# A change to a kernel

A Trainium2 kernel in raw Bass. Each change is traced through the code before it is run; then its result is given, and at the end why.

## The inputs

From the reference program:

~~~python
kernel_name = 'mk_seq_preln_d1_jaxref_r8_865fb7'
~~~

The reference program's inputs, by name, type and shape:

~~~text
L0_attn_hidden_states: float32 [8, 256, 256]
L0_attn_wq: float32 [2048, 256]
L0_attn_wk: float32 [512, 256]
L0_attn_wv: float32 [512, 256]
L0_attn_wo: float32 [256, 2048]
L0_attn_wq_s: float32 [2048, 256]
L0_attn_wk_s: float32 [512, 256]
L0_attn_wv_s: float32 [512, 256]
L0_attn_wo_s: float32 [256, 2048]
L0_ffn_gate_kernel: float32 [256, 8]
L0_ffn_w0_kernel: float32 [8, 256, 512]
L0_ffn_w1_kernel: float32 [8, 256, 512]
L0_ffn_wo_kernel: float32 [8, 512, 256]
~~~

## The kernel

This version passes the check below. Parts that the changes do not touch are left out, as marked.

~~~python
from contextlib import ExitStack
import numpy as np
import concourse.bass as bass
import concourse.mybir as mybir
F32 = mybir.dt.float32
F32R = mybir.dt.float32r
BF16 = mybir.dt.bfloat16
I32 = mybir.dt.int32
U32 = mybir.dt.uint32
ALU = mybir.AluOpType
ACT = mybir.ActivationFunctionType
AX = mybir.AxisListType
P = 128
BATCH, SEQ, EMB = 8, 256, 256
HEADS, KV_HEADS, HD = 32, 8, 64
GROUP = HEADS // KV_HEADS
KT = EMB // P
TT = SEQ // P
TILES = BATCH * TT
TOKENS = BATCH * SEQ
QK = (GROUP + 1) * HD
GW = QK + HD
PAIRS = GROUP // 2
THETA = 500000.0
EPS = 1e-5
MASKED = -1e30
STACK = GROUP * P + 3 * HD
EXPERTS, MLP = 8, 512
MT = MLP // P
BLOCKS = TOKENS * 2 // P + EXPERTS - 1
ROWS = BLOCKS * P
RSQRT_MAGIC = 1597463007.0
SILU = ACT.Silu
def shape_constants():
    inv = (np.float32(1.0) / np.power(np.float32(THETA), np.arange(0, HD, 2, dtype=np.float32) / np.float32(HD))).astype(np.float32)
    ang = np.arange(SEQ, dtype=np.float32)[:, None] * inv[None, :]
    cos, sin = np.cos(ang).astype(np.float32), np.sin(ang).astype(np.float32)
    cos2 = np.concatenate([cos, cos], 1).reshape(TT, P, HD).transpose(1, 0, 2)
    sin2 = np.concatenate([-sin, sin], 1).reshape(TT, P, HD).transpose(1, 0, 2)
    q, k = np.arange(P)[:, None], np.arange(P)[None, :]
    mask = np.concatenate([np.zeros((P, P)), np.where(k > q, MASKED, 0.0)], 1).astype(np.float32)
    ident = np.eye(P, dtype=np.float32)
    before = (q < k).astype(np.float32)
    ones = np.ones((P, P), np.float32)
    attn = np.concatenate([cos2.reshape(P, -1), sin2.reshape(P, -1), mask, ident], 1)
    rev = np.tile(EXPERTS - np.arange(EXPERTS, dtype=np.float32), TILES)
    steps = np.tile(P * np.arange(TILES, dtype=np.float32), EXPERTS)
    starts = np.repeat(P * np.arange(BLOCKS + 1, dtype=np.float32), EXPERTS)
    route = np.concatenate([before, ones, np.tile(np.concatenate([rev, steps, starts]), (P, 1))], 1)
    return np.ascontiguousarray(attn, np.float32), np.ascontiguousarray(route, np.float32)
def attention(nc, ctx, t, x_all, debug=None):
    def sb(name, shape, dt=F32):
        return ctx.enter_context(nc.sbuf_tensor(name, shape, dt))
    def sem(name):
        return ctx.enter_context(nc.semaphore(name))
# ... lines 56 to 59 left out
    ident = tables[:, 2 * TT * HD + 2 * P:2 * TT * HD + 3 * P]
    w_raw = sb("w_raw", [P, 2, KT * GW])
    wo_raw = sb("wo_raw", [P, 2, PAIRS * EMB])
    w_hi = sb("w_hi", [P, KT, KV_HEADS * GW], F32R)
    w_lo = sb("w_lo", [P, KT, KV_HEADS * GW], F32R)
    wo_hi = sb("wo_hi", [P, HEADS // 2 * EMB], F32R)
    wo_lo = sb("wo_lo", [P, HEADS // 2 * EMB], F32R)
# ... lines 67 to 70 left out
    xn = sb("xn", [P, TT, EMB])
# ... lines 72 to 92 left out
    def bank(name):
        return ctx.enter_context(nc.psum_tensor(name, [P, 512], F32))
# ... lines 95 to 102 left out
    w_in = [sem("w_in0"), sem("w_in1")]
    w_split = sem("w_split")
    w_hi_done = sem("w_hi_done")
    wo_in = [sem("wo_in0"), sem("wo_in1")]
    wo_hi_done = sem("wo_hi_done")
    wo_split = sem("wo_split")
    zeroed = sem("zeroed")
    step = sem("step")
    dve_passed = sem("dve_passed")
    pool_passed = sem("pool_passed")
    xn_done = sem("xn_done")
    xT_ps = sem("xT_ps")
# ... lines 115 to 138 left out
    o_lo_done = sem("o_lo_done")
    y_ps = sem("y_ps")
    y_added = sem("y_added")
    WO = PAIRS * EMB
    TURNS = BATCH * KV_HEADS
    def past(n, k):
        return not isinstance(n, int) or n >= k
    def turns(eng, turn):
        def pair(b, i, prepare, last):
            turn(b * KV_HEADS + i * 2, 0, i * 2, b, prepare, False)
            turn(b * KV_HEADS + i * 2 + 1, 1, i * 2 + 1, b, False, last)
        def rounds(b, last_batch):
            with eng.Fori(0, KV_HEADS // 2 - 1) as i:
                pair(b, i, False, False)
            pair(b, KV_HEADS // 2 - 1, not last_batch, last_batch)
# ... lines 154 to 160 left out
    block = ctx.enter_context(nc.Block())
    @block.sync
    def _(sp):
        sp.dma_start(tables[:, :], t["attn_consts"]).then_inc(consts_in, 16)
        x_dram = t["x"].rearrange("b (t p) e -> p (b t) e", p=P)
        sp.dma_start(x_all[:, 0:TT, :], x_dram[:, 0:TT, :]).then_inc(x_first_in, 16)
        for g in range(KV_HEADS):
            if g >= 2:
                sp.wait_ge(w_split, g - 1)
            sp.dma_start(w_raw[:, g % 2, :], t["w_qkv"][:, g, :]).then_inc(w_in[g % 2], 16)
            if g == 1:
                sp.dma_start(x_all[:, TT:TILES, :], x_dram[:, TT:TILES, :]).then_inc(x_rest_in, 16)
            if g >= 2:
                sp.wait_ge(wo_split, g - 1)
            sp.dma_start(wo_raw[:, g % 2, :], t["wo"][:, g * WO:(g + 1) * WO]).then_inc(wo_in[g % 2], 16)
    @block.tensor
    def _(pe):
        def x_transposes(first_tile):
            for tt in range(TT):
                pe.wait_ge(xn_done, first_tile + tt + 1)
                for k in range(KT):
                    mm = nc.tensor.transpose(work[tt][:, k * P:(k + 1) * P], xn[:, tt, k * P:(k + 1) * P], ident)
                mm.then_inc(xT_ps, 1)
        def project(m, parity, g, tt):
            ps = work[(tt + parity) % 2]
# ... lines 186 to 244 left out
        def output(n, g_out):
            pe.wait_ge(o_lo_done, n - 1)
            pe.wait_ge(y_added, n - 1)
            for tt in range(TT):
                i = 0
                for pair in range(PAIRS):
                    for o, w in ((oT_hi, wo_hi), (oT_lo, wo_hi), (oT_hi, wo_lo)):
                        mm = nc.tensor.matmul(y_bank[:, tt * EMB:(tt + 1) * EMB], o[:, pair, tt * P:(tt + 1) * P],
                                              w[:, bass.ds((g_out * PAIRS + pair) * EMB, EMB)],
                                              start=(i == 0), stop=(i == 3 * PAIRS - 1))
                        i += 1
            mm.then_inc(y_ps, 1)
        def turn(n, parity, g, b, prepare, last):
            m, odd = n + 1, 1 - parity
            g_next = (g + 1) % KV_HEADS
            pe.wait_ge(qT_done, n * 2 + 2)
            pe.wait_ge(kT_done, n + 1)
            scores(n, 0)
            if past(n, 1):
                prob_transposes(n - 1, 2)
            if not last:
                if isinstance(b, int) and b == 0 and not (isinstance(g, int) and g == KV_HEADS - 1):
                    pe.wait_ge(w_split, g + 2)
                if isinstance(g, int) and g == KV_HEADS - 1:
                    pe.wait_ge(xT_hi_done, b * TT + 2 * TT)
                    pe.wait_ge(xT_lo_done, b * TT + 2 * TT)
                project(m, odd, g_next, 0)
            scores(n, 1)
            if past(n, 1):
                prob_transposes(n - 1, 3)
            if not last:
                project(m, odd, g_next, 1)
            if past(n, 2):
                if isinstance(b, int) and b == 0:
                    pe.wait_ge(wo_split, g - 1)
                output(n, (g + KV_HEADS - 2) % KV_HEADS)
            scores(n, 2)
            if past(n, 1):
                if isinstance(n, int) and n == 1:
                    pe.wait_ge(zeroed, 1)
                values(n, odd, 0)
            scores(n, 3)
            if not last:
                q_transposes(m, odd, 0)
            prob_transposes(n, 0)
            if not last:
                q_transposes(m, odd, 1)
                k_transposes(m, odd)
            if past(n, 1):
                values(n, odd, 1)
            prob_transposes(n, 1)
            if prepare:
                pe.wait_ge(qT_done, m * 2 + 2)
                pe.wait_ge(kT_done, m + 1)
                x_transposes(b * TT + TT)
            if isinstance(n, int) and n == KV_HEADS - 1:
                pe.wait_ge(wo_split, KV_HEADS)
# ... lines 302 to 319 left out
    def _(act):
# ... lines 321 to 324 left out
        def split_stack(m, tt, first=False):
# ... lines 326 to 330 left out
        def copy_qT(m, parity, tt):
            act.wait_ge(qT_ps, m * 2 + tt + 1)
            nc.scalar.copy(qT[:, tt, :], work[(tt + parity) % 2][:, :]).then_inc(qT_done, 1)
        def copy_kT(m, parity):
            act.wait_ge(kT_ps, m + 1)
            nc.scalar.copy(kT[:, :, :], work[parity][:, :].rearrange("p (f q) -> p f q", f=2)).then_inc(kT_done, 1)
        def exponentials(n, h):
            s = h % 2
            act.wait_ge(s_read, n * GROUP + h + 3)
            act.wait_ge(probs_done, n * GROUP + h + 1)
            nc.scalar.activation(exps[:, s, 0:P], masked[:, s, 0:P], ACT.Exp, bias=neg_max[:, s, 0:1], scale=-1.0,
                                 accum_out=sums[:, s, 0:1])
            nc.scalar.activation(exps[:, s, P:3 * P], masked[:, s, P:3 * P], ACT.Exp, bias=neg_max[:, s, 1:2],
                                 scale=-1.0, accum_out=sums[:, s, 1:2]).then_inc(exp_done, 1)
        def probs_hi(n, h):
            act.wait_ge(pT_ps, n * GROUP + h + 5)
            nc.scalar.copy(pT_hi[:, h, :], p_bank[h % 2][:, 0:3 * P]).then_inc(pT_hi_done, 1)
        def out_hi(n):
            act.wait_ge(o_ps, n)
            nc.scalar.copy(oT_hi[:, :, :], o_bank[:, :].rearrange("p (pair q) -> p pair q", pair=PAIRS)).then_inc(o_hi_done, 1)
        def split_w(p, g):
            act.wait_ge(w_in[p], g * 8 - p * 8 + 16)
            nc.scalar.copy(w_hi[:, :, bass.ds(g * GW, GW)],
                           w_raw[:, p, :].rearrange("p (k n) -> p k n", k=KT)).then_inc(w_hi_done, 1)
        def split_wo(p, g):
            act.wait_ge(wo_in[p], g * 8 - p * 8 + 16)
            nc.scalar.copy(wo_hi[:, bass.ds(g * WO, WO)], wo_raw[:, p, :]).then_inc(wo_hi_done, 1)
        def turn(n, parity, g, b, prepare, last):
            m, odd = n + 1, 1 - parity
            exponentials(n, 0)
            if past(n, 1):
                probs_hi(n - 1, 2)
                probs_hi(n - 1, 3)
            if not last:
                split_stack(m, 0)
            exponentials(n, 1)
            if not last:
                split_stack(m, 1)
            exponentials(n, 2)
            if not last:
                copy_qT(m, odd, 0)
            exponentials(n, 3)
            probs_hi(n, 0)
            if not last:
                copy_qT(m, odd, 1)
                copy_kT(m, odd)
            if isinstance(b, int) and b == 0:
                if not prepare and not (isinstance(g, int) and g >= KV_HEADS - 2):
                    split_w(parity, g + 2)
                split_wo(parity, g)
            if past(n, 1):
                out_hi(n)
            probs_hi(n, 1)
            if prepare:
                x_hi(b * TT + TT, 0)
                x_hi(b * TT + TT + 1, 1)
# ... lines 387 to 401 left out
    def _(dve):
        chain = [0]
        def wait_own(ins):
            chain[0] += 1
            ins.then_inc(step, 1)
            dve.wait_ge(step, chain[0])
        def normalise(tile, tt, first=False):
# ... lines 409 to 418 left out
        def rope(m, parity, tt, first=False):
# ... lines 420 to 441 left out
        def maxima(n, h):
            s = h % 2
            dve.wait_ge(consts_in, 16)
            dve.wait_ge(s_ps, n * GROUP + h + 1)
            dve.wait_ge(exp_done, n * GROUP + h + 1)
            dve.sem_inc(dve_passed, 1)
            nc.vector.tensor_tensor_reduce(masked[:, s, 0:P], s_bank[s][:, 0:P], mask[:, P:2 * P], -(HD ** -0.5), 3e38,
                                           ALU.add, ALU.min, neg_max[:, s, 0:1])
            nc.vector.tensor_tensor_reduce(masked[:, s, P:3 * P], s_bank[s][:, SEQ:2 * SEQ], mask[:, 0:2 * P],
                                           -(HD ** -0.5), 3e38, ALU.add, ALU.min, neg_max[:, s, 1:2]).then_inc(s_read, 1)
# ... lines 452 to 459 left out
        def out_lo(n):
            dve.wait_ge(o_hi_done, n)
            nc.vector.tensor_tensor(oT_lo[:, :, :], o_bank[:, :].rearrange("p (pair q) -> p pair q", pair=PAIRS),
                                    oT_hi[:, :, :].bitcast(F32), ALU.subtract).then_inc(o_lo_done, 1)
        def add_out(n, b):
            dve.wait_ge(y_ps, n - 1)
            dve.wait_ge(y_added, n - 1)
            xs = x_all[:, bass.ds(b * TT, TT), :]
            nc.vector.tensor_tensor(xs, xs, y_bank[:, :].rearrange("p (t e) -> p t e", t=TT), ALU.add).then_inc(y_added, 1)
        def split_w(p, g):
            dve.wait_ge(w_hi_done, g + 1)
            nc.vector.tensor_tensor(w_lo[:, :, bass.ds(g * GW, GW)], w_raw[:, p, :].rearrange("p (k n) -> p k n", k=KT),
                                    w_hi[:, :, bass.ds(g * GW, GW)].bitcast(F32), ALU.subtract).then_inc(w_split, 1)
        def split_wo(p, g):
            dve.wait_ge(wo_hi_done, g + 1)
            nc.vector.tensor_tensor(wo_lo[:, bass.ds(g * WO, WO)], wo_raw[:, p, :],
                                    wo_hi[:, bass.ds(g * WO, WO)].bitcast(F32), ALU.subtract).then_inc(wo_split, 1)
        def turn(n, parity, g, b, prepare, last):
            m, odd = n + 1, 1 - parity
            maxima(n, 0)
            if not last:
                rope(m, odd, 0)
            if past(n, 1):
                probs_lo(n - 1, 2)
            inverses(n, 0)
            maxima(n, 1)
            if not last:
                rope(m, odd, 1)
                stack_low(m, 0)
            if past(n, 1):
                probs_lo(n - 1, 3)
            inverses(n, 1)
            maxima(n, 2)
            if not last:
                stack_low(m, 1)
            maxima(n, 3)
            if past(n, 2):
                add_out(n, b + (g + KV_HEADS - 2) // KV_HEADS - 1)
            inverses(n, 2)
            if prepare:
                normalise(b * TT + TT, 0)
                normalise(b * TT + TT + 1, 1)
            inverses(n, 3)
            probs_lo(n, 0)
            if isinstance(b, int) and b == 0:
                if not prepare and not (isinstance(g, int) and g >= KV_HEADS - 2):
                    split_w(parity, g + 2)
                split_wo(parity, g)
            if past(n, 1):
                out_lo(n)
            probs_lo(n, 1)
            if isinstance(n, int) and n == 0:
                dve.wait_ge(x_rest_in, 16)
                layernorm_stats(TT, TILES)
            if prepare:
                x_lo(b * TT + TT, 0)
                x_lo(b * TT + TT + 1, 1)
# ... lines 517 to 554 left out
    def _(pool):
        def rotate(m, tt, first=False):
            pool.wait_ge(rope_parts, m * 2 + tt + 1)
            if not first:
                pool.wait_ge(stack_hi, m * 2 + tt - 1)
                pool.wait_ge(stack_lo, m * 2 + tt - 1)
            nc.gpsimd.tensor_tensor(rotated[:, tt, :], by_cos[:, tt, :], by_sin[:, tt, :], ALU.add).then_inc(rope_done, 1)
        def divide(n, h):
            s = h % 2
            pool.wait_ge(inv_done, n * GROUP + h + 1)
            pool.wait_ge(pT_ps, n * GROUP + h + 1)
            pool.sem_inc(pool_passed, 1)
            nc.gpsimd.tensor_scalar(probs[:, h, 0:P], exps[:, s, 0:P], inv_sums[:, s, 0:1], 1.0, ALU.mult, ALU.mult)
            nc.gpsimd.tensor_scalar(probs[:, h, P:3 * P], exps[:, s, P:3 * P], inv_sums[:, s, 1:2], 1.0,
                                    ALU.mult, ALU.mult).then_inc(probs_done, 1)
        def split_v(m, parity):
            hi, lo = v_hi[:, parity, :, HD:2 * HD], v_lo[:, parity, :, HD:2 * HD]
            pool.wait_ge(v_read, m * 2 + 2)
            pool.sem_inc(pool_passed, 1)
            nc.gpsimd.tensor_copy(hi, v_raw[:, :, :]).then_inc(v_hi_done, 1)
            pool.wait_ge(v_hi_done, m + 1)
            nc.gpsimd.tensor_tensor(lo, v_raw[:, :, :], hi.bitcast(F32), ALU.subtract).then_inc(v_done, 1)
        def turn(n, parity, g, b, prepare, last):
            m = n + 1
            if past(n, 2):
                pool.wait_ge(o_ps, n - 1)
            split_v(n, parity)
            if not last:
                rotate(m, 0)
            divide(n, 0)
            if not last:
                rotate(m, 1)
            for h in range(1, GROUP):
                divide(n, h)
        pool.sem_inc(probs_done, 2)
        pool.sem_inc(pT_ps, GROUP)
        for z in (v_hi[:, :, :, :], v_lo[:, :, :, :]):
            ins = nc.gpsimd.memset(z.bitcast(F32), 0.0)
        ins.then_inc(zeroed, 1)
        pool.wait_ge(zeroed, 1)
        rotate(0, 0, True)
        rotate(0, 1, True)
        turns(pool, turn)
def route(nc, ctx, t, x_all, r):
    def sb(name, shape, dt=F32):
        return ctx.enter_context(nc.sbuf_tensor(name, shape, dt))
    def sem(name):
        return ctx.enter_context(nc.semaphore(name))
    TE = TILES * EXPERTS
    consts = sb("route_tables", [P, 2 * P + TE + TILES * EXPERTS + (BLOCKS + 1) * EXPERTS])
    before, ones = consts[:, 0:P], consts[:, P:2 * P]
    rev = consts[:, 2 * P:2 * P + TE].rearrange("p (t e) -> p t e", e=EXPERTS)
    steps = consts[:, 2 * P + TE:2 * P + 2 * TE].rearrange("p (e t) -> p e t", e=EXPERTS)
    starts = consts[:, 2 * P + 2 * TE:].rearrange("p (b e) -> p b e", e=EXPERTS)
    ident = sb("route_ident", [P, P])
    gate = sb("gate_in", [P, KT, EXPERTS])
    zeros = sb("zeros", [P, EMB])
    stats = sb("stats2", [P, TILES, 6])
    moments = sb("moments2", [P, TILES, 2])
    rstd = sb("rstd2", [P, TILES])
    newton = sb("newton2", [P, 2, TILES])
    xn = sb("xn2", [P, TILES, EMB])
# ... lines 617 to 631 left out
    row = sb("row", [P, 2, TILES])
    later = sb("later", [P, BLOCKS + 1, EXPERTS])
    owner = sb("owner", [P, BLOCKS + 1])
    tr_bank = [ctx.enter_context(nc.psum_tensor(f"tr{i}", [P, 512], F32)) for i in range(2)]
    logit_bank = ctx.enter_context(nc.psum_tensor("logit_bank", [P, 512], F32))
    rank_bank = ctx.enter_context(nc.psum_tensor("rank_bank", [P, 512], F32))
    consts_in = sem("route_consts_in")
    zero_set = sem("zero_set")
    cleared = sem("cleared")
    step = sem("route_step")
    xn_done = sem("xn2_done")
    xT_ps = sem("xT2_ps")
# ... lines 644 to 646 left out
    ranks_ps = sem("ranks_ps")
    gap_done = sem("gap_done")
    exp_done = sem("gap_exp_done")
    rows_done = sem("rows_done")
    scattered = sem("scattered")
    block = ctx.enter_context(nc.Block())
    @block.sync
    def _(sp):
        sp.dma_start(consts[:, :], t["route_consts"]).then_inc(consts_in, 16)
        sp.dma_start(ident[:, :], t["attn_consts"][:, 2 * TT * HD + 2 * P:]).then_inc(consts_in, 16)
        sp.dma_start(gate[:, :, :], t["gate"].rearrange("p (k e) -> p k e", k=KT)).then_inc(consts_in, 16)
        sp.wait_ge(zero_set, 1)
        src = zeros[:, :].rearrange("p (o e) -> p o e", o=1).to_broadcast([P, BLOCKS, EMB])
        sp.dma_start(t["x_sorted"].rearrange("(b p) e -> p b e", p=P), src).then_inc(cleared, 16)
        sp.wait_ge(cleared, 16)
    @block.gpsimd
    def _(pool):
        nc.gpsimd.memset(zeros[:, :], 0.0).then_inc(zero_set, 1)
        pool.wait_ge(cleared, 16)
        pool.wait_ge(rows_done, 1)
        for tile in range(TILES):
            for c in range(2):
                pool.indirect_dma_start(
                    out=t["x_sorted"], out_offset=bass.IndirectOffsetOnAxis(ap=r["rows"][:, c, tile:tile + 1], axis=0),
                    in_=xn[:, tile, :], in_offset=None).then_inc(scattered, 16)
        pool.wait_ge(scattered, 16 * 2 * TILES)
    @block.tensor
    def _(pe):
        def transposes(i):
            pe.wait_ge(xn_done, i + 1)
            if i >= 2:
                pe.wait_ge(xT_done, i - 1)
            for k in range(KT):
                mm = nc.tensor.transpose(tr_bank[i % 2][:, k * P:(k + 1) * P], xn[:, i, k * P:(k + 1) * P], ident[:, :])
            mm.then_inc(xT_ps, 1)
        def gate_logits(i):
            pe.wait_ge(xT_done, i + 1)
            for k in range(KT):
                mm = nc.tensor.matmul(logit_bank[:, i * EXPERTS:(i + 1) * EXPERTS], xT[:, i % 2, k * P:(k + 1) * P],
                                      gate[:, k, :], start=(k == 0), stop=(k == KT - 1))
            mm.then_inc(logits_ps, 1)
        pe.wait_ge(consts_in, 48)
        for i in range(TILES + 1):
            if i < TILES:
                transposes(i)
            if i >= 1:
                gate_logits(i - 1)
        pe.wait_ge(both_done, 1)
        m = both[:, :, :].rearrange("p t e -> p (t e)")
        nc.tensor.matmul(rank_bank[:, 0:TE], before, m, start=True, stop=True)
        nc.tensor.matmul(rank_bank[:, TE:2 * TE], ones, m, start=True, stop=True).then_inc(ranks_ps, 1)
    @block.scalar
    def _(act):
        for i in range(TILES):
            act.wait_ge(xT_ps, i + 1)
            if i >= 2:
                act.wait_ge(logits_ps, i - 1)
            nc.scalar.copy(xT[:, i % 2, :], tr_bank[i % 2][:, 0:KT * P]).then_inc(xT_done, 1)
        act.wait_ge(gap_done, 1)
        nc.scalar.activation(gap[:, :], gap[:, :], ACT.Exp).then_inc(exp_done, 1)
    @block.vector
    def _(dve):
        chain = [0]
        def wait_own(ins):
            chain[0] += 1
            ins.then_inc(step, 1)
            dve.wait_ge(step, chain[0])
        for i in range(TILES):
            ins = nc.vector.bn_stats(stats[:, i, :], x_all[:, i, :])
# ... lines 716 to 719 left out
        v, y, w = newton[:, 0, :], rstd[:, :], newton[:, 1, :]
        wait_own(nc.vector.tensor_scalar(v, moments[:, :, 1], EPS, None, ALU.add))
        wait_own(nc.vector.tensor_scalar(w.bitcast(I32), v.bitcast(I32), 1, None, ALU.logical_shift_right))
        wait_own(nc.vector.tensor_scalar(y.bitcast(I32), w.bitcast(I32), -1.0, RSQRT_MAGIC, ALU.mult, ALU.add))
# ... lines 724 to 731 left out
        def over_experts(a):
            return a.rearrange("p (t o) -> p t o", o=1).to_broadcast([P, TILES, EXPERTS])
# ... lines 734 to 765 left out
        for e in range(EXPERTS):
            wait_own(nc.vector.tensor_tensor(first_block[:, e + 1:e + 2], first_block[:, e:e + 1], blocks[:, e:e + 1], ALU.add))
        wait_own(nc.vector.tensor_scalar(first_block[:, :], first_block[:, :], float(P), None, ALU.mult))
        earlier = counts[:, 1 - side, :, :]
        wait_own(nc.vector.tensor_tensor(earlier, counts[:, side, :, :], total, ALU.subtract))
        firsts = first_block[:, 0:EXPERTS].rearrange("p (o e) -> p o e", o=1).to_broadcast([P, TILES, EXPERTS])
        wait_own(nc.vector.tensor_tensor(place[:, :, :], earlier, firsts, ALU.add))
        wait_own(nc.vector.tensor_tensor(place[:, :, :], place[:, :, :],
                                         rank_bank[:, 0:TE].rearrange("p (t e) -> p t e", e=EXPERTS), ALU.add))
        for c in range(2):
            wait_own(nc.vector.tensor_tensor(chosen[:, :, :], hot[c][:, :, :], place[:, :, :], ALU.mult))
            wait_own(nc.vector.tensor_reduce(row[:, c, :], chosen[:, :, :], AX.X, ALU.add))
        nc.vector.tensor_copy(r["rows"][:, :, :], row[:, :, :]).then_inc(rows_done, 1)
        bounds = first_block[:, 0:EXPERTS].rearrange("p (o e) -> p o e", o=1).to_broadcast([P, BLOCKS + 1, EXPERTS])
        wait_own(nc.vector.tensor_tensor(later[:, :, :], starts, bounds, ALU.is_ge))
        wait_own(nc.vector.tensor_reduce(owner[:, :], later[:, :, :], AX.X, ALU.add))
        wait_own(nc.vector.tensor_scalar(r["owners"][:, :], owner[:, :], -1.0, None, ALU.add))
def experts(nc, ctx, t, x_all, r):
    def sb(name, shape, dt=F32):
        return ctx.enter_context(nc.sbuf_tensor(name, shape, dt))
    def sem(name):
        return ctx.enter_context(nc.semaphore(name))
    WI, WO = 2 * KT * MLP, MT * EMB
    w_in = sb("w_in_all", [P, EXPERTS * WI])
    w_out = sb("w_out_all", [P, EXPERTS * WO])
    ident = sb("experts_ident", [P, P])
    xs = sb("xs", [P, 2, EMB])
    xT = sb("xsT", [P, 2, KT * P])
# ... lines 794 to 797 left out
    ya = sb("ya", [P, 2, TILES, EMB])
    def bank(name):
        return ctx.enter_context(nc.psum_tensor(name, [P, 512], F32))
    tx, h0, h1, tg, yb = bank("tx"), bank("h0"), bank("h1"), bank("tg"), bank("yb")
    weights_in = sem("weights_in")
    xs_in = [sem("xs_in0"), sem("xs_in1")]
    xT_ps = sem("xsT_ps")
    xT_done = sem("xsT_done")
# ... lines 806 to 811 left out
    yb_ps = sem("yb_ps")
    y_done = sem("y_done")
    y_out = [sem("y_out0"), sem("y_out1")]
    gathered = [sem(f"gathered{i}") for i in range(TILES)]
    weighed = sem("weighed")
    summed = sem("summed")
    stored = sem("stored")
    block = ctx.enter_context(nc.Block())
    x_sorted = t["x_sorted"].rearrange("(b p) e -> b p e", p=P)
    y_sorted = t["y_sorted"].rearrange("(b p) e -> b p e", p=P)
    @block.sync
    def _(sp):
        def load(j, p):
            sp.dma_start(xs[:, p, :], x_sorted[bass.ds(j, 1), :, :].rearrange("o p e -> (o p) e")).then_inc(xs_in[p], 16)
        load(0, 0)
        sp.dma_start(ident[:, :], t["attn_consts"][:, 2 * TT * HD + 2 * P:]).then_inc(weights_in, 16)
        for e in range(EXPERTS):
            sp.dma_start(w_in[:, e * WI:(e + 1) * WI], t["w_in"][:, e * WI:(e + 1) * WI]).then_inc(weights_in, 16)
        sp.dma_start(w_out[:, :], t["w_out"]).then_inc(weights_in, 16)
        load(1, 1)
        with sp.Fori(0, (BLOCKS - 3) // 2) as i:
            sp.wait_ge(xT_ps, i * 2 + 1)
            load(i * 2 + 2, 0)
            sp.wait_ge(xT_ps, i * 2 + 2)
            load(i * 2 + 3, 1)
        sp.wait_ge(xT_ps, BLOCKS - 2)
        load(BLOCKS - 1, 0)
        for i in range(TILES):
            sp.wait_ge(summed, i + 1)
            sp.dma_start(t["out"].rearrange("b (t p) e -> (b t) p e", p=P)[i], x_all[:, i, :]).then_inc(stored, 16)
        sp.wait_ge(stored, 16 * TILES)
    @block.tensor
    def _(pe):
        def x_transposes(j, p, first=False):
            pe.wait_ge(xs_in[p], (j - p) * 8 + 16)
            if not first:
                pe.wait_ge(xT_done, j)
            for k in range(KT):
                mm = nc.tensor.transpose(tx[:, k * P:(k + 1) * P], xs[:, p, k * P:(k + 1) * P], ident[:, :])
            mm.then_inc(xT_ps, 1)
        def hidden(j, p, expert, which):
            ps, done = ((h0, h0_ps), (h1, h1_ps))[which]
            for k in range(KT):
                mm = nc.tensor.matmul(ps[:, :], xT[:, p, k * P:(k + 1) * P],
                                      w_in[:, bass.ds(expert * WI + (which * KT + k) * MLP, MLP)],
                                      start=(k == 0), stop=(k == KT - 1))
            mm.then_inc(done, 1)
        def g_transposes(j):
            pe.wait_ge(gated_done, j + 1)
            for k in range(MT):
                mm = nc.tensor.transpose(tg[:, k * P:(k + 1) * P], gated[:, k * P:(k + 1) * P], ident[:, :])
            mm.then_inc(gT_ps, 1)
        def output(j, expert, first=False):
            pe.wait_ge(gT_done, j + 1)
            if not first:
                pe.wait_ge(y_done, j)
            for k in range(MT):
                mm = nc.tensor.matmul(yb[:, 0:EMB], gT[:, k * P:(k + 1) * P], w_out[:, bass.ds(expert * WO + k * EMB, EMB)],
                                      start=(k == 0), stop=(k == MT - 1))
            mm.then_inc(yb_ps, 1)
        def owner(j):
            return pe.value_load(r["owners"][0:1, bass.ds(j, 1)], min_val=0, max_val=EXPERTS - 1)
        def turn(j, p, last=False):
            expert, last_expert = owner(j), owner(j - 1)
            pe.wait_ge(xT_done, j + 1)
            pe.wait_ge(gated_done, j)
            hidden(j, p, expert, 0)
            g_transposes(j - 1)
            hidden(j, p, expert, 1)
            if not last:
                x_transposes(j + 1, 1 - p)
            output(j - 1, last_expert)
        pe.wait_ge(weights_in, 16 * (EXPERTS + 2))
        x_transposes(0, 0, True)
        expert = owner(0)
        pe.wait_ge(xT_done, 1)
        hidden(0, 0, expert, 0)
        hidden(0, 0, expert, 1)
        x_transposes(1, 1)
        with pe.Fori(0, (BLOCKS - 3) // 2) as i:
            turn(i * 2 + 1, 1)
            turn(i * 2 + 2, 0)
        turn(BLOCKS - 2, 1)
        turn(BLOCKS - 1, 0, last=True)
        g_transposes(BLOCKS - 1)
        output(BLOCKS - 1, owner(BLOCKS - 1))
    @block.scalar
    def _(act):
        def x_copy(j, p):
            act.wait_ge(xT_ps, j + 1)
            nc.scalar.copy(xT[:, p, :], tx[:, 0:KT * P]).then_inc(xT_done, 1)
        def silu(j):
            act.wait_ge(h0_ps, j + 1)
            nc.scalar.activation(act_h[:, :], h0[:, :], SILU).then_inc(silu_done, 1)
        def g_copy(j):
            act.wait_ge(gT_ps, j + 1)
            nc.scalar.copy(gT[:, :], tg[:, :]).then_inc(gT_done, 1)
        def turn(j, p, last=False):
            act.wait_ge(gated_done, j)
            silu(j)
            g_copy(j - 1)
            if not last:
                x_copy(j + 1, 1 - p)
        x_copy(0, 0)
        silu(0)
        x_copy(1, 1)
        with act.Fori(0, (BLOCKS - 3) // 2) as i:
            turn(i * 2 + 1, 1)
            turn(i * 2 + 2, 0)
        turn(BLOCKS - 2, 1)
        turn(BLOCKS - 1, 0, last=True)
        g_copy(BLOCKS - 1)
    @block.vector
    def _(dve):
        def gate_rows(j, first=False):
            dve.wait_ge(silu_done, j + 1)
            dve.wait_ge(h1_ps, j + 1)
            if not first:
                dve.wait_ge(gT_ps, j)
            nc.vector.tensor_tensor(gated[:, :], h1[:, :], act_h[:, :], ALU.mult).then_inc(gated_done, 1)
        def y_copy(j, p, fresh=False):
            dve.wait_ge(yb_ps, j + 1)
            if not fresh:
                dve.wait_ge(y_out[p], (j - p) * 8)
            nc.vector.tensor_copy(y[:, p, :], yb[:, 0:EMB]).then_inc(y_done, 1)
        gate_rows(0, True)
        gate_rows(1)
        y_copy(0, 0, True)
        gate_rows(2)
        y_copy(1, 1, True)
        with dve.Fori(0, (BLOCKS - 3) // 2) as i:
            gate_rows(i * 2 + 3)
            y_copy(i * 2 + 2, 0)
            gate_rows(i * 2 + 4)
            y_copy(i * 2 + 3, 1)
        y_copy(BLOCKS - 1, 0)
        for i in range(TILES):
            xt = x_all[:, i, :]
            dve.wait_ge(gathered[i], 32)
            nc.vector.scalar_tensor_tensor(out=xt, in0=ya[:, 0, i, :], scalar=r["weights"][:, 0, i:i + 1], in1=xt,
                                           op0=ALU.mult, op1=ALU.add).then_inc(weighed, 1)
            dve.wait_ge(weighed, i + 1)
            nc.vector.scalar_tensor_tensor(out=xt, in0=ya[:, 1, i, :], scalar=r["weights"][:, 1, i:i + 1], in1=xt,
                                           op0=ALU.mult, op1=ALU.add).then_inc(summed, 1)
    @block.gpsimd
    def _(pool):
        def store(j, p):
            pool.wait_ge(y_done, j + 1)
            pool.dma_start(y_sorted[bass.ds(j, 1), :, :].rearrange("o p e -> (o p) e"), y[:, p, :]).then_inc(y_out[p], 16)
        store(0, 0)
        with pool.Fori(0, (BLOCKS - 1) // 2) as i:
            store(i * 2 + 1, 1)
            store(i * 2 + 2, 0)
        pool.wait_ge(y_out[0], 16 * ((BLOCKS + 1) // 2))
        pool.wait_ge(y_out[1], 16 * (BLOCKS // 2))
        for i in range(TILES):
            for c in range(2):
                pool.indirect_dma_start(
                    out=ya[:, c, i, :], out_offset=None, in_=t["y_sorted"],
                    in_offset=bass.IndirectOffsetOnAxis(ap=r["rows"][:, c, i:i + 1], axis=0)).then_inc(gathered[i], 16)
def program(nc, t):
    t = dict(t)
    t["x_sorted"] = nc.dram_tensor("x_sorted", [ROWS, EMB], F32).ap()
    t["y_sorted"] = nc.dram_tensor("y_sorted", [ROWS, EMB], F32).ap()
    with ExitStack() as outer:
        x_all = outer.enter_context(nc.sbuf_tensor("x_all", [P, TILES, EMB], F32))
        r = {
            "rows": outer.enter_context(nc.sbuf_tensor("rows", [P, 2, TILES], U32)),
            "weights": outer.enter_context(nc.sbuf_tensor("weights", [P, 2, TILES], F32)),
            "owners": outer.enter_context(nc.sbuf_tensor("owners", [P, BLOCKS + 1], I32)),
        }
        with ExitStack() as ctx:
            attention(nc, ctx, t, x_all)
        with ExitStack() as ctx:
            route(nc, ctx, t, x_all, r)
        with ExitStack() as ctx:
            experts(nc, ctx, t, x_all, r)
def laid_out(x, wq, wk, wv, wo, gate, w0, w1, w2):
    wqT = wq.T.reshape(KT, P, KV_HEADS, GROUP * HD)
    wkT = wk.T.reshape(KT, P, KV_HEADS, HD)
# ... lines 992 to 994 left out
    attn, route = shape_constants()
# ... lines 996 to 1002 left out
def kernel(L0_attn_hidden_states, L0_attn_wq, L0_attn_wk, L0_attn_wv, L0_attn_wo, L0_attn_wq_s, L0_attn_wk_s,
# ... lines 1004 to 1010 left out
    t = {name: nc.dram_tensor(name, a.shape, mybir.dt.from_np(a.dtype), kind="ExternalInput").ap()
         for name, a in arrays.items()}
    t["out"] = nc.dram_tensor("out", (BATCH, SEQ, EMB), F32, kind="ExternalOutput").ap()
# ... lines 1014 to 1016 left out
~~~

## The check

Each version is built for the chip and then run in the instruction-level simulator with its race detector on. The run must end, and the outputs must be finite and agree with the reference within bounds. A version can fail by a data race, a semaphore race, a deadlock, NaN or inf, wrong values, a read of memory that it has not written, or a refusal by the build. The simulator fills memory that was never written with NaN and refuses most reads of bytes that still belong to an earlier tile.

## Change 1, to the kernel above

~~~diff
--- before.py
+++ after.py
@@ -28,9 +28,10 @@
 EXPERTS, MLP = 8, 512
 MT = MLP // P
 BLOCKS = TOKENS * 2 // P + EXPERTS - 1
-ROWS = BLOCKS * P
+PAIRS_ALL = 2 * TOKENS
 RSQRT_MAGIC = 1597463007.0
 SILU = ACT.Silu
+WI, WO = 2 * KT * MLP, MT * EMB
 def shape_constants():
     inv = (np.float32(1.0) / np.power(np.float32(THETA), np.arange(0, HD, 2, dtype=np.float32) / np.float32(HD))).astype(np.float32)
     ang = np.arange(SEQ, dtype=np.float32)[:, None] * inv[None, :]
@@ -46,9 +47,12 @@
     rev = np.tile(EXPERTS - np.arange(EXPERTS, dtype=np.float32), TILES)
     steps = np.tile(P * np.arange(TILES, dtype=np.float32), EXPERTS)
     starts = np.repeat(P * np.arange(BLOCKS + 1, dtype=np.float32), EXPERTS)
-    route = np.concatenate([before, ones, np.tile(np.concatenate([rev, steps, starts]), (P, 1))], 1)
+    lanes = np.arange(P, dtype=np.float32)
+    codes = (P + P * np.arange(2 * TILES, dtype=np.float32))[None, :] + lanes[:, None]
+    route = np.concatenate([before, ones, np.tile(np.concatenate([rev, steps, starts]), (P, 1)),
+                            np.tile(lanes, (P, 1)), codes, lanes[:, None]], 1)
     return np.ascontiguousarray(attn, np.float32), np.ascontiguousarray(route, np.float32)
-def attention(nc, ctx, t, x_all, debug=None):
+def attention(nc, ctx, t, x_all, r=None):
     def sb(name, shape, dt=F32):
         return ctx.enter_context(nc.sbuf_tensor(name, shape, dt))
     def sem(name):
@@ -139,7 +143,7 @@
     o_lo_done = sem("o_lo_done")
     y_ps = sem("y_ps")
     y_added = sem("y_added")
-    WO = PAIRS * EMB
+    GO = PAIRS * EMB
     TURNS = BATCH * KV_HEADS
     def past(n, k):
         return not isinstance(n, int) or n >= k
@@ -172,7 +176,9 @@
                 sp.dma_start(x_all[:, TT:TILES, :], x_dram[:, TT:TILES, :]).then_inc(x_rest_in, 16)
             if g >= 2:
                 sp.wait_ge(wo_split, g - 1)
-            sp.dma_start(wo_raw[:, g % 2, :], t["wo"][:, g * WO:(g + 1) * WO]).then_inc(wo_in[g % 2], 16)
+            sp.dma_start(wo_raw[:, g % 2, :], t["wo"][:, g * GO:(g + 1) * GO]).then_inc(wo_in[g % 2], 16)
+        if r is not None:
+            sp.dma_start(r["w_out"][:, :], t["w_out"]).then_inc(r["weights_in"], 16)
     @block.tensor
     def _(pe):
         def x_transposes(first_tile):
@@ -354,7 +360,7 @@
                            w_raw[:, p, :].rearrange("p (k n) -> p k n", k=KT)).then_inc(w_hi_done, 1)
         def split_wo(p, g):
             act.wait_ge(wo_in[p], g * 8 - p * 8 + 16)
-            nc.scalar.copy(wo_hi[:, bass.ds(g * WO, WO)], wo_raw[:, p, :]).then_inc(wo_hi_done, 1)
+            nc.scalar.copy(wo_hi[:, bass.ds(g * GO, GO)], wo_raw[:, p, :]).then_inc(wo_hi_done, 1)
         def turn(n, parity, g, b, prepare, last):
             m, odd = n + 1, 1 - parity
             exponentials(n, 0)
@@ -472,8 +478,8 @@
                                     w_hi[:, :, bass.ds(g * GW, GW)].bitcast(F32), ALU.subtract).then_inc(w_split, 1)
         def split_wo(p, g):
             dve.wait_ge(wo_hi_done, g + 1)
-            nc.vector.tensor_tensor(wo_lo[:, bass.ds(g * WO, WO)], wo_raw[:, p, :],
-                                    wo_hi[:, bass.ds(g * WO, WO)].bitcast(F32), ALU.subtract).then_inc(wo_split, 1)
+            nc.vector.tensor_tensor(wo_lo[:, bass.ds(g * GO, GO)], wo_raw[:, p, :],
+                                    wo_hi[:, bass.ds(g * GO, GO)].bitcast(F32), ALU.subtract).then_inc(wo_split, 1)
         def turn(n, parity, g, b, prepare, last):
             m, odd = n + 1, 1 - parity
             maxima(n, 0)
@@ -601,14 +607,15 @@
     def sem(name):
         return ctx.enter_context(nc.semaphore(name))
     TE = TILES * EXPERTS
-    consts = sb("route_tables", [P, 2 * P + TE + TILES * EXPERTS + (BLOCKS + 1) * EXPERTS])
+    at = 2 * P + 2 * TE + (BLOCKS + 1) * EXPERTS
+    consts = sb("route_tables", [P, at + P + 2 * TILES + 1])
     before, ones = consts[:, 0:P], consts[:, P:2 * P]
     rev = consts[:, 2 * P:2 * P + TE].rearrange("p (t e) -> p t e", e=EXPERTS)
     steps = consts[:, 2 * P + TE:2 * P + 2 * TE].rearrange("p (e t) -> p e t", e=EXPERTS)
-    starts = consts[:, 2 * P + 2 * TE:].rearrange("p (b e) -> p b e", e=EXPERTS)
+    starts = consts[:, 2 * P + 2 * TE:at].rearrange("p (b e) -> p b e", e=EXPERTS)
+    lanes, codes, lane = consts[:, at:at + P], consts[:, at + P:at + P + 2 * TILES], consts[:, at + P + 2 * TILES:]
     ident = sb("route_ident", [P, P])
     gate = sb("gate_in", [P, KT, EXPERTS])
-    zeros = sb("zeros", [P, EMB])
     stats = sb("stats2", [P, TILES, 6])
     moments = sb("moments2", [P, TILES, 2])
     rstd = sb("rstd2", [P, TILES])
@@ -632,12 +639,18 @@
     row = sb("row", [P, 2, TILES])
     later = sb("later", [P, BLOCKS + 1, EXPERTS])
     owner = sb("owner", [P, BLOCKS + 1])
+    rows = sb("rows", [P, 2 * TILES], I32)
+    row_part = sb("row_part", [P, 2, 2 * TILES], I32)
+    row_block = sb("row_block", [P, 2 * TILES])
+    row_lane = sb("row_lane", [P, 2 * TILES])
+    lane_hot = sb("lane_hot", [P, 2 * TILES, P])
+    block_hot = sb("block_hot", [P, 2 * TILES, BLOCKS])
+    pair_of = sb("pair_of", [P, 2, BLOCKS])
     tr_bank = [ctx.enter_context(nc.psum_tensor(f"tr{i}", [P, 512], F32)) for i in range(2)]
     logit_bank = ctx.enter_context(nc.psum_tensor("logit_bank", [P, 512], F32))
     rank_bank = ctx.enter_context(nc.psum_tensor("rank_bank", [P, 512], F32))
+    pair_bank = ctx.enter_context(nc.psum_tensor("pair_bank", [P, 512], F32))
     consts_in = sem("route_consts_in")
-    zero_set = sem("zero_set")
-    cleared = sem("cleared")
     step = sem("route_step")
     xn_done = sem("xn2_done")
     xT_ps = sem("xT2_ps")
@@ -647,29 +660,18 @@
     ranks_ps = sem("ranks_ps")
     gap_done = sem("gap_done")
     exp_done = sem("gap_exp_done")
-    rows_done = sem("rows_done")
-    scattered = sem("scattered")
+    block_hot_done = sem("block_hot_done")
+    lane_hot_done = sem("lane_hot_done")
+    pairs_ps = sem("pairs_ps")
+    xn_out = sem("xn_out")
     block = ctx.enter_context(nc.Block())
     @block.sync
     def _(sp):
         sp.dma_start(consts[:, :], t["route_consts"]).then_inc(consts_in, 16)
         sp.dma_start(ident[:, :], t["attn_consts"][:, 2 * TT * HD + 2 * P:]).then_inc(consts_in, 16)
         sp.dma_start(gate[:, :, :], t["gate"].rearrange("p (k e) -> p k e", k=KT)).then_inc(consts_in, 16)
-        sp.wait_ge(zero_set, 1)
-        src = zeros[:, :].rearrange("p (o e) -> p o e", o=1).to_broadcast([P, BLOCKS, EMB])
-        sp.dma_start(t["x_sorted"].rearrange("(b p) e -> p b e", p=P), src).then_inc(cleared, 16)
-        sp.wait_ge(cleared, 16)
-    @block.gpsimd
-    def _(pool):
-        nc.gpsimd.memset(zeros[:, :], 0.0).then_inc(zero_set, 1)
-        pool.wait_ge(cleared, 16)
-        pool.wait_ge(rows_done, 1)
-        for tile in range(TILES):
-            for c in range(2):
-                pool.indirect_dma_start(
-                    out=t["x_sorted"], out_offset=bass.IndirectOffsetOnAxis(ap=r["rows"][:, c, tile:tile + 1], axis=0),
-                    in_=xn[:, tile, :], in_offset=None).then_inc(scattered, 16)
-        pool.wait_ge(scattered, 16 * 2 * TILES)
+        for e in range(EXPERTS):
+            sp.dma_start(r["w_in"][:, e * WI:(e + 1) * WI], t["w_in"][:, e * WI:(e + 1) * WI]).then_inc(r["weights_in"], 16)
     @block.tensor
     def _(pe):
         def transposes(i):
@@ -695,6 +697,12 @@
         m = both[:, :, :].rearrange("p t e -> p (t e)")
         nc.tensor.matmul(rank_bank[:, 0:TE], before, m, start=True, stop=True)
         nc.tensor.matmul(rank_bank[:, TE:2 * TE], ones, m, start=True, stop=True).then_inc(ranks_ps, 1)
+        pe.wait_ge(block_hot_done, 1)
+        for i in range(2 * TILES):
+            pe.wait_ge(lane_hot_done, i // (TILES // 2) + 1)
+            mm = nc.tensor.matmul(pair_bank[:, 0:BLOCKS], lane_hot[:, i, :], block_hot[:, i, :],
+                                  start=(i == 0), stop=(i == 2 * TILES - 1))
+        mm.then_inc(pairs_ps, 1)
     @block.scalar
     def _(act):
         for i in range(TILES):
@@ -702,8 +710,13 @@
             if i >= 2:
                 act.wait_ge(logits_ps, i - 1)
             nc.scalar.copy(xT[:, i % 2, :], tr_bank[i % 2][:, 0:KT * P]).then_inc(xT_done, 1)
+            if i % 4 == 3:
+                act.wait_ge(xn_done, i + 1)
+                nc.scalar.dma_start(t["xn"].rearrange("(t p) e -> p t e", p=P)[:, i - 3:i + 1, :],
+                                    xn[:, i - 3:i + 1, :]).then_inc(xn_out, 16)
         act.wait_ge(gap_done, 1)
         nc.scalar.activation(gap[:, :], gap[:, :], ACT.Exp).then_inc(exp_done, 1)
+        act.wait_ge(xn_out, 16 * TILES // 4)
     @block.vector
     def _(dve):
         chain = [0]
@@ -775,19 +788,39 @@
         for c in range(2):
             wait_own(nc.vector.tensor_tensor(chosen[:, :, :], hot[c][:, :, :], place[:, :, :], ALU.mult))
             wait_own(nc.vector.tensor_reduce(row[:, c, :], chosen[:, :, :], AX.X, ALU.add))
-        nc.vector.tensor_copy(r["rows"][:, :, :], row[:, :, :]).then_inc(rows_done, 1)
+        wait_own(nc.vector.tensor_copy(rows[:, :], row[:, :, :].rearrange("p c t -> p (c t)")))
+        nc.vector.tensor_scalar(row_part[:, 0, :], rows[:, :], 7, None, ALU.logical_shift_right)
+        wait_own(nc.vector.tensor_scalar(row_part[:, 1, :], rows[:, :], P - 1, None, ALU.bitwise_and))
+        nc.vector.tensor_copy(row_block[:, :], row_part[:, 0, :])
+        wait_own(nc.vector.tensor_copy(row_lane[:, :], row_part[:, 1, :]))
+        def spread(a, n):
+            return a.rearrange("p (t o) -> p t o", o=1).to_broadcast([P, a.shape[1], n])
+        blocks_line = starts[:, 0:BLOCKS, 0].rearrange("p (o b) -> p o b", o=1).to_broadcast([P, 2 * TILES, BLOCKS])
+        wait_own(nc.vector.tensor_scalar(row_block[:, :], row_block[:, :], float(P), None, ALU.mult))
+        wait_own(nc.vector.tensor_tensor(block_hot[:, :, :], blocks_line, spread(row_block[:, :], BLOCKS), ALU.is_equal))
+        nc.vector.tensor_tensor(block_hot[:, :, :], block_hot[:, :, :], spread(codes, BLOCKS), ALU.mult).then_inc(block_hot_done, 1)
+        lanes_line = lanes.rearrange("p (o q) -> p o q", o=1).to_broadcast([P, TILES // 2, P])
+        for i in range(0, 2 * TILES, TILES // 2):
+            nc.vector.tensor_tensor(lane_hot[:, i:i + TILES // 2, :], lanes_line, spread(row_lane[:, i:i + TILES // 2], P),
+                                    ALU.is_equal).then_inc(lane_hot_done, 1)
         bounds = first_block[:, 0:EXPERTS].rearrange("p (o e) -> p o e", o=1).to_broadcast([P, BLOCKS + 1, EXPERTS])
         wait_own(nc.vector.tensor_tensor(later[:, :, :], starts, bounds, ALU.is_ge))
         wait_own(nc.vector.tensor_reduce(owner[:, :], later[:, :, :], AX.X, ALU.add))
-        wait_own(nc.vector.tensor_scalar(r["owners"][:, :], owner[:, :], -1.0, None, ALU.add))
+        nc.vector.tensor_scalar(r["owners"][:, :], owner[:, :], -1.0, None, ALU.add)
+        dve.wait_ge(pairs_ps, 1)
+        wait_own(nc.vector.tensor_scalar(pair_of[:, 0, :], pair_bank[:, 0:BLOCKS], lane, None, ALU.max))
+        nc.vector.tensor_copy(r["to_pair"][:, :], pair_of[:, 0, :])
+        wait_own(nc.vector.tensor_scalar(pair_of[:, 1, :], pair_of[:, 0, :], float(TOKENS - P), None, ALU.add))
+        wait_own(nc.vector.tensor_copy(r["from_token"][:, :], pair_of[:, 1, :]))
+        wait_own(nc.vector.tensor_scalar(r["from_token"][:, :], r["from_token"][:, :], TOKENS - 1, None, ALU.bitwise_and))
 def experts(nc, ctx, t, x_all, r):
     def sb(name, shape, dt=F32):
         return ctx.enter_context(nc.sbuf_tensor(name, shape, dt))
     def sem(name):
         return ctx.enter_context(nc.semaphore(name))
-    WI, WO = 2 * KT * MLP, MT * EMB
-    w_in = sb("w_in_all", [P, EXPERTS * WI])
-    w_out = sb("w_out_all", [P, EXPERTS * WO])
+    w_in, w_out, weights_in = r["w_in"], r["w_out"], r["weights_in"]
+    from_now = sb("from_now", [P, 2], U32)
+    to_now = sb("to_now", [P, 2], U32)
     ident = sb("experts_ident", [P, P])
     xs = sb("xs", [P, 2, EMB])
     xT = sb("xsT", [P, 2, KT * P])
@@ -799,7 +832,7 @@
     def bank(name):
         return ctx.enter_context(nc.psum_tensor(name, [P, 512], F32))
     tx, h0, h1, tg, yb = bank("tx"), bank("h0"), bank("h1"), bank("tg"), bank("yb")
-    weights_in = sem("weights_in")
+    ident_in = sem("experts_ident_in")
     xs_in = [sem("xs_in0"), sem("xs_in1")]
     xT_ps = sem("xsT_ps")
     xT_done = sem("xsT_done")
@@ -812,30 +845,25 @@
     yb_ps = sem("yb_ps")
     y_done = sem("y_done")
     y_out = [sem("y_out0"), sem("y_out1")]
-    gathered = [sem(f"gathered{i}") for i in range(TILES)]
+    pool_passed = sem("experts_pool_passed")
+    from_ready = sem("from_ready")
+    to_ready = sem("to_ready")
+    QUARTERS = 4
+    pairs_in = [sem(f"pairs_in{i}") for i in range(QUARTERS)]
     weighed = sem("weighed")
     summed = sem("summed")
     stored = sem("stored")
     block = ctx.enter_context(nc.Block())
-    x_sorted = t["x_sorted"].rearrange("(b p) e -> b p e", p=P)
-    y_sorted = t["y_sorted"].rearrange("(b p) e -> b p e", p=P)
     @block.sync
     def _(sp):
-        def load(j, p):
-            sp.dma_start(xs[:, p, :], x_sorted[bass.ds(j, 1), :, :].rearrange("o p e -> (o p) e")).then_inc(xs_in[p], 16)
-        load(0, 0)
-        sp.dma_start(ident[:, :], t["attn_consts"][:, 2 * TT * HD + 2 * P:]).then_inc(weights_in, 16)
-        for e in range(EXPERTS):
-            sp.dma_start(w_in[:, e * WI:(e + 1) * WI], t["w_in"][:, e * WI:(e + 1) * WI]).then_inc(weights_in, 16)
-        sp.dma_start(w_out[:, :], t["w_out"]).then_inc(weights_in, 16)
-        load(1, 1)
-        with sp.Fori(0, (BLOCKS - 3) // 2) as i:
-            sp.wait_ge(xT_ps, i * 2 + 1)
-            load(i * 2 + 2, 0)
-            sp.wait_ge(xT_ps, i * 2 + 2)
-            load(i * 2 + 3, 1)
-        sp.wait_ge(xT_ps, BLOCKS - 2)
-        load(BLOCKS - 1, 0)
+        sp.dma_start(ident[:, :], t["attn_consts"][:, 2 * TT * HD + 2 * P:]).then_inc(ident_in, 16)
+        sp.wait_ge(y_out[0], 16 * ((BLOCKS + 1) // 2))
+        sp.wait_ge(y_out[1], 16 * (BLOCKS // 2))
+        pairs = t["y_pairs"][P:, :].rearrange("(c t p) e -> p c t e", c=2, p=P)
+        step = TILES // QUARTERS
+        for i in range(QUARTERS):
+            for c in range(2):
+                sp.dma_start(ya[:, c, i * step:(i + 1) * step, :], pairs[:, c, i * step:(i + 1) * step, :]).then_inc(pairs_in[i], 16)
         for i in range(TILES):
             sp.wait_ge(summed, i + 1)
             sp.dma_start(t["out"].rearrange("b (t p) e -> (b t) p e", p=P)[i], x_all[:, i, :]).then_inc(stored, 16)
@@ -881,8 +909,9 @@
             if not last:
                 x_transposes(j + 1, 1 - p)
             output(j - 1, last_expert)
-        pe.wait_ge(weights_in, 16 * (EXPERTS + 2))
+        pe.wait_ge(ident_in, 16)
         x_transposes(0, 0, True)
+        pe.wait_ge(weights_in, 16 * (EXPERTS + 1))
         expert = owner(0)
         pe.wait_ge(xT_done, 1)
         hidden(0, 0, expert, 0)
@@ -947,7 +976,7 @@
         y_copy(BLOCKS - 1, 0)
         for i in range(TILES):
             xt = x_all[:, i, :]
-            dve.wait_ge(gathered[i], 32)
+            dve.wait_ge(pairs_in[i * QUARTERS // TILES], 32)
             nc.vector.scalar_tensor_tensor(out=xt, in0=ya[:, 0, i, :], scalar=r["weights"][:, 0, i:i + 1], in1=xt,
                                            op0=ALU.mult, op1=ALU.add).then_inc(weighed, 1)
             dve.wait_ge(weighed, i + 1)
@@ -955,33 +984,50 @@
                                            op0=ALU.mult, op1=ALU.add).then_inc(summed, 1)
     @block.gpsimd
     def _(pool):
-        def store(j, p):
+        def gather(j, p, first=False):
+            if not first:
+                pool.wait_ge(xT_ps, j - 1)
+                pool.sem_inc(pool_passed, 1)
+            nc.gpsimd.tensor_copy(from_now[:, p:p + 1], r["from_token"][:, bass.ds(j, 1)]).then_inc(from_ready, 1)
+            pool.wait_ge(from_ready, j + 1)
+            pool.indirect_dma_start(
+                out=xs[:, p, :], out_offset=None, in_=t["xn"],
+                in_offset=bass.IndirectOffsetOnAxis(ap=from_now[:, p:p + 1], axis=0)).then_inc(xs_in[p], 16)
+        def scatter(j, p):
             pool.wait_ge(y_done, j + 1)
-            pool.dma_start(y_sorted[bass.ds(j, 1), :, :].rearrange("o p e -> (o p) e"), y[:, p, :]).then_inc(y_out[p], 16)
-        store(0, 0)
-        with pool.Fori(0, (BLOCKS - 1) // 2) as i:
-            store(i * 2 + 1, 1)
-            store(i * 2 + 2, 0)
-        pool.wait_ge(y_out[0], 16 * ((BLOCKS + 1) // 2))
-        pool.wait_ge(y_out[1], 16 * (BLOCKS // 2))
-        for i in range(TILES):
-            for c in range(2):
-                pool.indirect_dma_start(
-                    out=ya[:, c, i, :], out_offset=None, in_=t["y_sorted"],
-                    in_offset=bass.IndirectOffsetOnAxis(ap=r["rows"][:, c, i:i + 1], axis=0)).then_inc(gathered[i], 16)
+            pool.sem_inc(pool_passed, 1)
+            nc.gpsimd.tensor_copy(to_now[:, p:p + 1], r["to_pair"][:, bass.ds(j, 1)]).then_inc(to_ready, 1)
+            pool.wait_ge(to_ready, j + 1)
+            pool.indirect_dma_start(
+                out=t["y_pairs"], out_offset=bass.IndirectOffsetOnAxis(ap=to_now[:, p:p + 1], axis=0),
+                in_=y[:, p, :], in_offset=None).then_inc(y_out[p], 16)
+        gather(0, 0, True)
+        gather(1, 1, True)
+        with pool.Fori(0, (BLOCKS - 3) // 2) as i:
+            gather(i * 2 + 2, 0)
+            scatter(i * 2, 0)
+            gather(i * 2 + 3, 1)
+            scatter(i * 2 + 1, 1)
+        gather(BLOCKS - 1, 0)
+        for j in range(BLOCKS - 3, BLOCKS):
+            scatter(j, j % 2)
 def program(nc, t):
     t = dict(t)
-    t["x_sorted"] = nc.dram_tensor("x_sorted", [ROWS, EMB], F32).ap()
-    t["y_sorted"] = nc.dram_tensor("y_sorted", [ROWS, EMB], F32).ap()
+    t["xn"] = nc.dram_tensor("xn_rows", [TOKENS, EMB], F32).ap()
+    t["y_pairs"] = nc.dram_tensor("y_pairs", [P + PAIRS_ALL, EMB], F32).ap()
     with ExitStack() as outer:
         x_all = outer.enter_context(nc.sbuf_tensor("x_all", [P, TILES, EMB], F32))
         r = {
-            "rows": outer.enter_context(nc.sbuf_tensor("rows", [P, 2, TILES], U32)),
+            "to_pair": outer.enter_context(nc.sbuf_tensor("to_pair", [P, BLOCKS], U32)),
+            "from_token": outer.enter_context(nc.sbuf_tensor("from_token", [P, BLOCKS], U32)),
             "weights": outer.enter_context(nc.sbuf_tensor("weights", [P, 2, TILES], F32)),
             "owners": outer.enter_context(nc.sbuf_tensor("owners", [P, BLOCKS + 1], I32)),
+            "w_out": outer.enter_context(nc.sbuf_tensor("w_out_all", [P, EXPERTS * WO], F32)),
+            "weights_in": outer.enter_context(nc.semaphore("weights_in")),
         }
         with ExitStack() as ctx:
-            attention(nc, ctx, t, x_all)
+            attention(nc, ctx, t, x_all, r)
+        r["w_in"] = outer.enter_context(nc.sbuf_tensor("w_in_all", [P, EXPERTS * WI], F32))
         with ExitStack() as ctx:
             route(nc, ctx, t, x_all, r)
         with ExitStack() as ctx:
~~~

### Trace

1. The hunks, in order.
- Constants: `ROWS` goes; `PAIRS_ALL` = 4096; global `WI` = 2048, `WO` = 1024. BLOCKS = 39, TILES = 16.
- `shape_constants`: route table gains `lanes` (128 columns), `codes` (32), `lane` (1).
- `attention` takes `r`; local `WO` becomes `GO` = 512 in four places.
- Attention SP: new DMA into `r["w_out"]`, `weights_in` += 16.
- `route`: `consts` widened; `zeros` dropped; new `rows`, `row_part`, `row_block`, `row_lane`, `lane_hot`, `block_hot`, `pair_of`; PSUM `pair_bank`; four new semaphores.
- Route SP: clear and Pool scatter removed, with waits on `zero_set`, `cleared`, `rows_done`, `scattered`; eight `w_in` loads added.
- Route PE: 32 matmuls into `pair_bank`.
- Route ACT: four DMAs of `xn` to `t["xn"]` on `xn_out`.
- Route DVE: builds the one-hots, `to_pair`, `from_token`.
- `experts`: weights come from `r`; `from_now`, `to_now` [128, 2]; new semaphores.
- Experts SP: loads `ya` from `y_pairs`. PE waits split. DVE waits on `pairs_in`.
- Experts Pool: `gather` and `scatter` by indirect DMA.
- `program`: DRAM `xn_rows`, `y_pairs`; `w_out`, `weights_in`, `w_in` move to the outer scope.

2. Space. Attention grows by `w_out`, 8·1024·4 = 32 KiB per partition; lines 56 to 92 are partly left out, so that total cannot be formed. Route, printed tensors: `x_all` 16, `w_out` 32, `w_in` 64, `xn` 16, `lane_hot` 16, `block_hot` 4.9, `consts` 3.9 KiB, about 153 KiB before small ones. Route PSUM holds five printed banks of eight.

3. Weights. `weights_in` gets 16 from attention and 8·16 from route: 144, and PE waits `16 * (EXPERTS + 1)` = 144, the full count, before `hidden(0, 0, expert, 0)`. `ident_in` at 16 precedes the first transpose. Both destinations are outer tensors, so in-flight loads land in memory that no later tensor reuses. The `GO` rename keeps 512 throughout.

4. `xn` store. At i = 3, 7, 11, 15 ACT waits `xn_done` 4, 8, 12, 16, then stores four tiles. `act.wait_ge(xn_out, 16 * TILES // 4)` = 64 is all four DMAs, before the block ends. The writers of `xn` (lines 724 to 731) are left out. Row t·128+p is token p of tile t.

5. Route DVE chain. Three instructions lack `wait_own`: the shift, the `row_block` copy, the `to_pair` copy. The shift is followed by the waited `bitwise_and`; the `row_block` copy by the waited `row_lane` copy; their readers come after those waits. The Trainium skill, "VectorE: DVE Perf Modes", says a semaphore or one intervening DVE op removes the stale read, and both stand here. `to_pair` and `owners` are read only in the next block. Shift and mask go I32 to I32, and U32 to U32 for `from_token`. All SBUF inputs start at partition 0.

6. Route PE. `block_hot_done` 1 follows the multiply. `lane_hot_done` steps 1 to 4 for chunks 0-7, 8-15, 16-23, 24-31; PE waits `i // 8 + 1`: i = 0 gives 1, i = 17 gives 3, i = 31 gives 4. One group with `start=(i == 0)` writes [128, 39] in its own bank; DVE reads it after `pairs_ps`. `rank_bank` is a different bank.

7. Values. Slot (block b, lane q) receives code 128 + 128·i + p with i = c·16 + t, at most 4223. Empty slots hold 0, and max with `lane` gives q < 128, a dump row unique within one DMA. `from_token` = (code + 1920) & 2047 = (128·i + p) mod 2048 = 128·t + p; empty slots give 1920 + q, in range. `y_pairs[P:]` as (c t p) matches the code, and all 4096 pair rows are written once.

8. Counts in experts. The loop runs 18 trips: gathers 2..37, scatters 0..35; then gather 38 and scatters 36, 37, 38. `from_ready` and `to_ready` reach j+1 in order. Parity 0 scatters 20 times (320), parity 1 19 times (304), equal to SP's two waits. `pairs_in[i]` gets 32 and DVE waits 32 with index i·4//16. Deadlock? `gather(2)` needs `xT_ps` 1, from gather 0. `scatter(0)` needs `output(0)` in turn 1, after `x_transposes(2)`, whose gather is issued earlier. `scatter(1)` needs turn 2, hence gather 3, issued just before. The same lead holds to gather 38. No cycle forms.

9. Reuse of `from_now` and `xs`. `gather(j)` overwrites column p, which gather j-2's DMA read. `pool.wait_ge(xT_ps, j - 1)` covers transposes of block j-2, and those followed `pe.wait_ge(xs_in[p], (j - p) * 8 + 16)`, the completion of that DMA. For j = 2: `xT_ps` 1, `xs_in[0]` 16. Both buffers are closed by that line, and `xs_in[p]` never has two DMAs in flight.

10. Reuse of `to_now`. Does the copy in `scatter(j)` wait for scatter j-2's DMA, which reads the column? Pool waits only `y_done` j+1, raised by `y_copy(j)`, which waited `dve.wait_ge(y_out[p], (j - p) * 8)`. For j = 2: 16, scatter 0 complete. For j = 3: 16 on `y_out[1]`. For j = 20: 160, ten scatters 0..18. For j = 38: 304, nineteen scatters 0..36. The chain closes it.

11. Dump rows of `y_pairs`. Every block with empty slots writes rows q < 128. Scatter j and j-2 are ordered by step 10. Are j and j-1 ordered? Scatter 1 waits `y_done` 2 and `to_ready` 2. `y_copy(1, 1, True)` waits on no `y_out`. Later, `y_copy(j)` waits only `y_out[p]` of its own parity; PE's chain (`xs_in`, `y_done`, `gT_done`) carries no `y_out` of block j-1, and Pool never waits on `y_out`. The Trainium skill, "DMA: Bandwidth & Descriptors", states that two DMAs on one queue are not ordered except by the completion semaphore. So adjacent scatters are unordered.

12. Do adjacent scatters share bytes? 39 blocks hold 4992 slots for 4096 pairs, so 896 are empty. An expert's partial block fills low lanes and leaves high lanes empty. Blocks used equal the sum of ceil(count/128), between 32 and 39. At 39 every empty slot lies in the experts' last blocks, adjacent only if an expert owns a single block. At 38 or fewer, block 38 is wholly empty and writes rows 0..127, while block 37 is either empty or the partial end of the last expert, so both write row 127 unless expert 7 fills its block exactly. With drawn counts the padding averages about 64 per expert, near 512 in all, giving about 36 used blocks; then blocks 35 to 38 collide pairwise. The old `store` gave each block its own rows of `y_sorted`.

13. Weighing. Counts, indices and buffer reuse close, and no output value depends on the dump rows. The remaining fault is the write against write on `y_pairs` rows 0..127 between scatters of opposite parity, such as 37 and 38, with no semaphore between them; it depends on the routing counts but holds for nearly all of them. The unformed attention space total would come earlier as a build refusal, but no printed line shows it. The forecast is a data race on `y_pairs`.

Verdict before the run: it fails with a data race (chance of passing: 30 in 100).

### Result

The version failed with a data race.

~~~text
RaceCondition: Single-core race (core 0)
WRITE(y_pairs) without proper synchronization with prior op WRITE(y_pairs) that updates y_out0 to 304, but this WRITE only waited on y_out0 >= 288. Both are SDMA packets (numbered per (queue, engine) ring, over the whole run, in the order their producers registered them): prior is packet #75 on SWDGE queue 0 (qPoolDynamic) engine 0; current is packet #76 on SWDGE queue 0 (qPoolDynamic) engine 0: same ring (engine 0), but no packet from #75 up to (not including) #76 carries DMB or WB, and a bit on the later packet itself orders nothing before it. Remedy: DMB or WB on the earlier packet (or one  [cut]
Prior Instruction I-6396 :  PL DMACopy out=[dt.float32@y_pairs_set:[[256, 4224], [1, 256]]] in=[dt.float32@y_set:[[512, 128], [1, 256]], dt.uint32@to_now_set:[[2, 128], [1, 1]], R[Pool_last_index_6394]] queue=qPoolDynamic mode=Copy oob_is_err=True cce_op=AluOpType.bypass single_packet=False ant_dge_precooked=False  update:S[y_out0]+=16
Current Instruction I-6403 :  PL DMACopy out=[dt.float32@y_pairs_set:[[256, 4224], [1, 256]]] in=[dt.float32@y_set+256:[[512, 128], [1, 256]], dt.uint32@to_now_set+1:[[2, 128], [1, 1]], R[Pool_last_index_6401]] queue=qPoolDynamic mode=Copy oob_is_err=True cce_op=AluOpType.bypass single_packet=False ant_dge_precooked=False  update:S[y_out1]+=16
~~~

## Trying a fix

Steps 11 and 12 found it. The prior write, raising `y_out0` to 304, is scatter 36; the current one is scatter 37, covered only to 288, scatter 34. The remedy text is cut. Each `scatter` must wait for every earlier scatter of the other parity, `(j + p) * 8`.

~~~diff
--- before.py
+++ after.py
@@ -996,4 +996,5 @@
         def scatter(j, p):
             pool.wait_ge(y_done, j + 1)
+            pool.wait_ge(y_out[1 - p], (j + p) * 8)
             pool.sem_inc(pool_passed, 1)
             nc.gpsimd.tensor_copy(to_now[:, p:p + 1], r["to_pair"][:, bass.ds(j, 1)]).then_inc(to_ready, 1)
~~~

Scatter 37 now waits for 304 on `y_out[0]`, all nineteen even scatters before it; scatter 38 waits for 304 on `y_out[1]`. Same-parity order already holds through `y_copy`. Every counted increment comes from an earlier Pool DMA, so no cycle forms, and uncounted increments are issued after the wait. Scatter 0 waits for zero, which is harmless. Memory is unchanged. The remaining risk is a fault in the final `y_pairs` loads or weighing, hidden so far. Chance of passing: 90 in 100.

The patched version passed the check.

The run passed, so with the two tail pairs ordered no further fault shows, and scatter 0's wait for zero is harmless; nothing was run on a chip. The patch cures the fault. The cause's "Each `scatter` must wait" is too wide: up to scatter 36 the gather issued in between already gave the order, so those waits are redundant. Scatter 37 can no longer overlap 36, nor 38 overlap 37; 36 and 38 were already ordered through `y_copy`. No other printed place needs mending.

## Why change 1 failed

The rule is in the Trainium skill, "DMA: Bandwidth & Descriptors": a write on one ring is not ordered by the ring after an earlier DMA's write, and the kernel author's means is the completion semaphore. The message prints the whole of `y_pairs` as the destination of both scatters, so the shared dump rows are read from the code, not from the message. In the passing kernel `store` had no such wait either, but each block wrote its own rows of `y_sorted`.

On a chip (not run) the output would not suffer: the code reads only `t["y_pairs"][P:, :]`, never the contested rows.

The trace in hindsight. The trace's forecast was right, and steps 11 and 12 decided it. The message names blocks 36 and 37, not step 13's example of 37 and 38. Step 12's "about 36 used blocks" was a guess; the message does not give the count. Step 11's "adjacent scatters are unordered" is too wide, and so is step 13's "between scatters of opposite parity": up to block 36, gather j+2 is issued between scatters j-1 and j, scatter j depends on its `xs_in` count through `x_transposes(j + 2)` and `output(j)`, and a completion increment lands only after every earlier write of its engine. Scatters 36 and 37 are the first pair with no gather between them. Step 5 is false in "Three instructions lack `wait_own`": the `r["owners"]` write lacks it too, so four carry neither wait nor increment. Steps 2 and 4 rested on left-out lines; the build succeeded, which settles the attention space doubt. The trace named no second fault, and the patched version showed none.

To carry over. When an indirect scatter sends padding slots to shared dump rows, check that each scatter is ordered after the completion of the one just before it, for example by a wait on its semaphore or on the full count of a later DMA of the same queue whose increments follow its writes on every engine. Per-parity semaphores that order j after j-2 do not by themselves order j after j-1.
